# A change to a kernel

A Trainium2 kernel in Tile for eight cores. Each change is traced through the code before it is run; then its result is given, and at the end why.

## The inputs

From the reference program:

~~~python
kernel_name = 'mk_seq_preln_d1_jaxref_r8_2bed22'
~~~

The reference program's inputs, by name, type and shape, before any split over the cores:

~~~text
L0_attn_x: bfloat16 [2, 2048, 128]
L0_attn_in_proj_w: bfloat16 [128, 512]
L0_attn_conv_w: bfloat16 [256, 4]
L0_attn_conv_b: bfloat16 [256]
L0_attn_x_proj_w: bfloat16 [256, 40]
L0_attn_dt_proj_w: bfloat16 [8, 256]
L0_attn_dt_proj_b: bfloat16 [256]
L0_attn_A_log: bfloat16 [256, 16]
L0_attn_D: bfloat16 [256]
L0_attn_out_proj_w: bfloat16 [256, 128]
L0_attn_ln_g: bfloat16 [128]
L0_attn_ln_b: bfloat16 [128]
L0_ffn_centroids: bfloat16 [8, 128]
L0_ffn_gamma: bfloat16 [8, 128]
L0_ffn_beta: bfloat16 [8, 128]
L0_ffn_W1: bfloat16 [8, 512, 128]
L0_ffn_b1: bfloat16 [8, 512]
L0_ffn_W2: bfloat16 [8, 128, 512]
L0_ffn_b2: bfloat16 [8, 128]
~~~

## The kernel

This version passes the check below.

~~~python
from concourse import mybir
import concourse.bass as bass
F32 = mybir.dt.float32
BF = mybir.dt.bfloat16
U32 = mybir.dt.uint32
AF = mybir.ActivationFunctionType
OP = mybir.AluOpType
RG = [list(range(8))]
NCH = 4
TC = 512
TL = 64
PAD = 32
EPS = 1e-5
NEG = -1e30
DLY = 2
LOOK = 4
def input_shard_spec():
    return {
        "L0_attn_dt_proj_w": (None, "core_b"),
        "L0_attn_dt_proj_b": ("core_b",),
        "L0_attn_A_log": ("core_b", "hbm"),
        "L0_attn_D": ("core_b",),
    }
def kernel(tc, ins, outs):
    nc = tc.nc
    V, S, G, PE, SY = nc.vector, nc.scalar, nc.gpsimd, nc.tensor, nc.sync
    I = {k[3:]: v[tuple(slice(None) for _ in v.shape)] for k, v in ins.items()}
    out = outs[0][:, :, :]
    from contextlib import ExitStack
    with ExitStack() as st:
        P = st.enter_context(tc.sbuf_pool(name="const", bufs=1))
        W = st.enter_context(tc.sbuf_pool(name="work", bufs=2))
        DR = st.enter_context(tc.tile_pool(name="dr", bufs=1, space=bass.MemoryType.DRAM))
        PJ = st.enter_context(tc.psum_pool(name="pj", bufs=3))
        YP = st.enter_context(tc.psum_pool(name="yp", bufs=1))
        TR = st.enter_context(tc.psum_pool(name="tr", bufs=1))
        HP = st.enter_context(tc.psum_pool(name="hp", bufs=2))
        MO = st.enter_context(tc.psum_pool(name="mo", bufs=1))
        xb = P.tile([128, PAD + NCH * TC], BF, name="xb")
        wt = P.tile([128, 8, 1024], BF, name="wt")
        ys = P.tile([128, NCH, 8, TL], BF, name="ys")
        yr = P.tile([128, NCH, 8, TL], BF, name="yr")
        fs_ = P.tile([128, NCH, 128], BF, name="fs_")
        fin = P.tile([128, NCH, 8, 128], BF, name="fin")
        st.enter_context(tc.manual_schedule())
        cc = st.enter_context(tc.collective(replica_groups=RG, shared_outs=[xb[:, PAD:], wt[:], yr[:], fin[:]], sems=3 * NCH + 1))
        SX, SW, SYR, SF = cc.sems[0:NCH], cc.sems[NCH], cc.sems[NCH + 1:2 * NCH + 1], cc.sems[2 * NCH + 1:3 * NCH + 1]
        one = P.tile([128, 1], F32, name="one")
        G.memset(one[:], 1.0)
        idf = P.tile([128, 128], F32, name="idf")
        G.memset(idf[:], 1.0)
        G.affine_select(out=idf[:], in_=idf[:], compare_op=OP.is_equal, fill=0.0, base=0,
                        pattern=[[-1, 128]], channel_multiplier=1)
        nh = P.tile([128, 8], F32, name="nh")
        G.memset(nh[:], -0.5)
        iot = P.tile([128, 8], F32, name="iot")
        iou = P.tile([128, 8], mybir.dt.int32, name="iou")
        G.iota(iou[:], pattern=[[1, 8]], base=0, channel_multiplier=0)
        mb = P.tile([128, 8, 512], BF, name="mb")
        ohT = [P.tile([128, 128], BF, name=f"ohT{k}") for k in range(2)]
        nid = P.tile([8, 8], F32, name="nid")
        pidg = G.partition_id()
        gb = (pidg >> 1) & 1
        go = 1 - gb
        G.tensor_scalar(nid[:], idf[0:8, 0:8], 1.0, -NEG, OP.subtract, OP.mult)
        for t in ohT:
            G.memset(t[:], 0.0)
        G.memset(mb[:], 0.0)
        x0 = P.tile([128, 2, 4, 128], BF, name="x0")
        xv0 = I["attn_x"].rearrange("b (c k p) d -> b c p k d", c=NCH, k=4)
        SY.dma_start(out=x0[:, 0], in_=xv0[0, 0])
        SY.dma_start(out=x0[:, 1], in_=xv0[1, 0])
        pid = SY.partition_id()
        rowa = P.tile([4, 128], BF, name="rowa")
        rows = P.tile([32, 128], BF, name="rows")
        V.memset(rows[:], 0.0)
        alog = P.tile([128, 8], BF, name="alog")
        S.dma_start(out=alog[:], in_=I["attn_A_log"][:, :])
        S.dma_start(out=rowa[0:1, :], in_=I["attn_ln_g"].unsqueeze(0))
        S.dma_start(out=rowa[1:2, :], in_=I["attn_ln_b"].unsqueeze(0))
        S.dma_start(out=rowa[2:4, :], in_=I["attn_conv_b"].rearrange("(b d) -> b d", b=2))
        ip = P.tile([128, 2, 2, 128], BF, name="ip")
        SY.dma_start(out=ip[:].rearrange("p z b d -> p (z b d)"), in_=I["attn_in_proj_w"][:, :])
        cwb = P.tile([128, 2, 512], BF, name="cwb")
        S.dma_start(out=cwb[:].rearrange("p b f -> p (b f)"),
                    in_=I["attn_conv_w"].rearrange("d k -> (d k)").unsqueeze(0).broadcast_to((128, 1024)))
        am = P.tile([128, 8], F32, name="am")
        S.activation(am[:], alog[:], AF.Exp)
        S.activation(one[:], one[:], AF.Sqrt)
        wx = P.tile([128, 2, 40], BF, name="wx")
        SY.dma_start(out=wx[:], in_=I["attn_x_proj_w"].rearrange("(b d) c -> d b c", b=2))
        xt = P.tile([128, NCH, 128], BF, name="xt")
        xv = I["attn_x"].rearrange("b (c r t) d -> b r t c d", c=NCH, r=8)
        SY.dma_start(out=xt[0:64, :, :], in_=xv[0, bass.ds(pid, 1)].squeeze(0))
        SY.dma_start(out=xt[64:128, :, :], in_=xv[1, bass.ds(pid, 1)].squeeze(0))
        dtw = P.tile([8, 128], BF, name="dtw")
        SY.dma_start(out=dtw[:], in_=I["attn_dt_proj_w"][:, :])
        w1r = P.tile([128, 4, 128], BF, name="w1r")
        SY.dma_start(out=w1r[:], in_=I["ffn_W1"][bass.ds(pid, 1)].squeeze(0).rearrange("(k f) d -> f k d", k=4))
        w2r = P.tile([128, 512], BF, name="w2r")
        SY.dma_start(out=w2r[:], in_=I["ffn_W2"][bass.ds(pid, 1)].squeeze(0))
        b1t = P.tile([8, 512], BF, name="b1t")
        SY.dma_start(out=b1t[:], in_=I["ffn_b1"][:, :])
        SY.dma_start(out=rows[4:5, :], in_=I["attn_dt_proj_b"].unsqueeze(0))
        SY.dma_start(out=rows[5:6, :], in_=I["attn_D"].unsqueeze(0))
        SY.dma_start(out=rows[6:14, :], in_=I["ffn_gamma"][:, :])
        SY.dma_start(out=rows[14:22, :], in_=I["ffn_beta"][:, :])
        SY.dma_start(out=rows[22:30, :], in_=I["ffn_centroids"][:, :])
        wo = P.tile([128, 2, 128], BF, name="wo")
        SY.dma_start(out=wo[:], in_=I["attn_out_proj_w"].rearrange("(b d) m -> d b m", b=2))
        b2 = P.tile([128, 128], BF, name="b2")
        V.memset(b2[:], 0.0)
        SY.dma_start(out=b2[0:8, :], in_=I["ffn_b2"][:, :])
        idb = P.tile([128, 128], BF, name="idb")
        wrm = P.tile([128, 512], BF, name="wrm")
        V.memset(wrm[:], 0.0)
        V.memset(xb[:, 0:PAD], 0.0)
        V.tensor_copy(idb[:], idf[:])
        pidv = V.partition_id()
        va = (pidv >> 2) & 1
        vb = (pidv >> 1) & 1
        vo = 1 - vb
        vh = pidv & 1
        def warm(k):
            for _ in range(k):
                w = PJ.tile([128, 512], F32, name="wps", tag="pj")
                PE.matmul(w[:], wrm[:, 0:128], wrm[:], start=True, stop=True)
        def lnstat(src, name):
            st6 = P.tile([128, 4, 6], F32, name="st" + name)
            mv = P.tile([128, 4, 2], F32, name="mv" + name)
            for c in range(4):
                V.bn_stats(st6[:, c, :], src[:, c, :])
            for c in range(4):
                V.bn_aggr(mv[:, c, :], st6[:, c, :])
            rs = P.tile([128, 2, 4], F32, name="rs" + name)
            V.tensor_scalar(rs[:, 0, :], mv[:, :, 1], 1.0 + EPS, EPS * EPS, OP.mult, OP.add)
            V.tensor_scalar(rs[:, 1, :], mv[:, :, 1], EPS, None, OP.add)
            return mv, rs
        warm(18)
        pa = P.tile([128, 4], F32, name="pa")
        pps0 = TR.tile([128, 4], BF, name="pps0", tag="tr")
        PE.transpose(pps0[:], rowa[:], idb[0:4, 0:4])
        xh = P.tile([128, 4, 128], F32, name="xh")
        x0o = x0[:, bass.ds(va, 1)].squeeze(1)
        mv0, rs0 = lnstat(x0o, "a")
        rq0 = P.tile([128, 2, 4], F32, name="rq0")
        S.activation(rq0[:], rs0[:], AF.Sqrt)
        S.activation(one[:], one[:], AF.Silu)
        wk = P.tile([128, 2, 4, 128], BF, name="wk")
        for j, v in ((0, gb), (1, go)):
            G.tensor_tensor(wk[:, j, :, :], ip[:, 0, bass.ds(v, 1), :].broadcast_to((128, 4, 128)),
                            cwb[:, bass.ds(v, 1), :].squeeze(1).rearrange("p (d k) -> p k d", k=4), OP.mult)
        rr0 = P.tile([128, 2, 4], F32, name="rr0")
        V.reciprocal(rr0[:], rq0[:])
        tph = [PJ.tile([128, 256], F32, name="tp", tag="pj") for _ in range(2)]
        for k in range(4):
            V.tensor_scalar(xh[:, k, :], x0o[:, k, :], mv0[:, k, 0:1], rr0[:, 0, k:k + 1], OP.subtract, OP.mult)
            PE.transpose(tph[k // 2][:, (k % 2) * 128:(k % 2 + 1) * 128], xh[:, k, :], idf[:])
        V.tensor_copy(pa[:], pps0[:])
        LNG, LNB = pa[:, 0:1], pa[:, 1:2]
        V.tensor_scalar(xb[:, PAD:PAD + 256], tph[0][:], LNG, LNB, OP.mult, OP.add)
        S.activation(xb[:, PAD + 256:PAD + 512], tph[1][:], AF.Identity, scale=LNG, bias=LNB)
        CB = P.tile([128, 2], F32, name="cb")
        V.tensor_copy(CB[:, 0:1], pa[:, 2:4][:, bass.ds(vb, 1)])
        V.tensor_copy(CB[:, 1:2], pa[:, 2:4][:, bass.ds(vo, 1)])
        mv, rsb = lnstat(xt, "b")
        rr = P.tile([128, 2, 4], F32, name="rr")
        G.tensor_tensor(rr[:].rearrange("p a c -> p (a c)"), rsb[:].rearrange("p a c -> p (a c)"), nh[:], OP.pow)
        for e in range(8):
            G.tensor_scalar(mb[0:8, e, :], b1t[:], idf[0:8, e:e + 1], nid[:, e:e + 1], OP.mult, OP.add)
        xs = P.tile([128, NCH, 2, 4, TL], BF, name="xs")
        tpx = TR.tile([128, 3, 128], F32, name="tpx", tag="tr")
        def xn_send():
            for c in range(1, NCH):
                V.tensor_scalar(xh[:, c, :], xt[:, c, :], mv[:, c, 0:1], rr[:, 0, c:c + 1], OP.subtract, OP.mult)
                PE.transpose(tpx[:, c - 1, :], xh[:, c, :], idf[:])
            for c in range(1, NCH):
                src = tpx[:, c - 1, :].rearrange("p (a t) -> p a t", a=2).unsqueeze(2).broadcast_to((128, 2, 4, TL))
                V.tensor_scalar(xs[:, c], src, LNG, LNB, OP.mult, OP.add)
                dst = xb[:, PAD + c * TC:PAD + (c + 1) * TC].rearrange("p (r t) -> p r t", r=8)
                inc = cc.remote_dma_broadcast_einops(dst, xs[:, c].rearrange("p a x t -> p (a x) t"), remote_sem=SX[c],
                                                     rearrange="R p S f -> S p R f")
                cc.wait_inc(SX[c], inc, acquire=[xb[:, PAD + c * TC:PAD + (c + 1) * TC]])
        ddg = P.tile([128, 128], BF, name="ddg")
        dh = P.tile([128, 1], F32, name="dh")
        sel = P.tile([16, 8, 128], BF, name="sel")
        wz = P.tile([128, 128], BF, name="wz")
        avg = P.tile([128, 128], F32, name="avg")
        cen = P.tile([128, 8], F32, name="cen")
        def early_params():
            V.tensor_copy(sel[:], idb[0:16, 0:8].unsqueeze(2).broadcast_to((16, 8, 128)))
            V.tensor_copy(wz[:], ip[:, 1, bass.ds(vb, 1), :].squeeze(1))
        def late_params():
            V.tensor_scalar(dh[:], DD, 0.5, None, OP.mult)
            V.tensor_scalar(ddg[:], idb[:], dh[:], None, OP.mult)
            V.tensor_copy(iot[:], iou[:])
            V.memset(avg[:], 1.0 / 128)
            cm = TR.tile([128, 8], F32, name="cm", tag="tr")
            PE.matmul(cm[:], avg[:], CEN, start=True, stop=True)
            V.tensor_tensor(cen[:], CEN, cm[:], OP.subtract)
        uo = P.tile([128, NCH, TC], BF, name="uo")
        ux = P.tile([128, NCH, TC], BF, name="ux")
        zs = P.tile([128, NCH, TC], F32, name="zs")
        dbc = P.tile([16, NCH, TC], BF, name="dbc")
        de = P.tile([128, NCH, TC], F32, name="de")
        du = P.tile([128, NCH, TC], BF, name="du")
        xv1 = P.tile([128, NCH, 128], F32, name="xv1")
        def conv(c, s):
            dst = (uo, ux)[s]
            ps = PJ.tile([128, TC], F32, name="ps", tag="pj")
            for k in range(4):
                o = PAD + c * TC - 3 + k
                PE.matmul(ps[:], wk[:, s, k, :], xb[:, o:o + TC], start=(k == 0), stop=(k == 3))
            S.activation(dst[:, c, :], ps[:], AF.Silu, bias=CB[:, s:s + 1])
        def zproj(c):
            ps = PJ.tile([128, TC], F32, name="ps", tag="pj")
            PE.matmul(ps[:], wz[:], xb[:, PAD + c * TC:PAD + (c + 1) * TC], start=True, stop=True)
            S.activation(zs[:, c, :], ps[:], AF.Silu)
        dps = {}
        def dtproj(c):
            ps = PJ.tile([128, TC], F32, name="psd", tag="pj")
            for i, (x, s, j) in enumerate(((uo, 0, 0), (uo, 0, 1), (ux, 1, 0), (ux, 1, 1))):
                PE.matmul(ps[:], wd[:, j, s, :], x[:, c, :], start=(i == 0), stop=(i == 3))
            dps[c] = ps
        def xproj(c):
            ps = PJ.tile([16, TC], F32, name="psx", tag="pj")
            PE.matmul(ps[:], wxx[:, 0, 8:24], uo[:, c, :], start=True, stop=False)
            PE.matmul(ps[:], wxx[:, 1, 8:24], ux[:, c, :], start=False, stop=True)
            if c == 0:
                V.tensor_copy(dbc[:, c, :], ps[:])
            else:
                S.activation(dbc[:, c, :], ps[:], AF.Copy)
        def softplus(c):
            S.activation(de[:, c, :], dps[c][:], AF.Softplus, bias=DTB)
            (V if c <= 1 else G).tensor_tensor(du[:, c, :], de[:, c, :], uo[:, c, :], OP.mult)
        bc = {}
        scr = {}
        def bstore(c):
            scr[c] = DR.tile([16, TC], BF, name=f"scr{c}")
            SY.dma_start(out=scr[c][:], in_=dbc[:, c, :])
        def bload(c, *parts):
            for s in parts:
                bc[c, s] = W.tile([128, 4, TC], BF, name=f"bc{s}")
                SY.dma_start(out=bc[c, s][:], in_=scr[c][s * 4:s * 4 + 4, :].unsqueeze(0).broadcast_to((128, 4, TC)))
        das, hh, yps = {}, {}, {}
        def expo(c, n):
            da = W.tile([128, TC], F32, name="da", bufs=8)
            S.activation(da[:], de[:, c, :], AF.Exp, scale=am[:, n:n + 1])
            das[c, n] = da
        bps = {}
        def bsel(n):
            bps[n] = HP.tile([128, TC], F32, name="bp", tag="hp")
            PE.matmul(bps[n][:], sel[:, n, :], dbc[:, 0, :], start=True, stop=True)
        dbs = {}
        def dbu(c, n):
            db = W.tile([128, TC], BF, name="db", bufs=4)
            V.tensor_tensor(db[:], du[:, c, :], bps[n][:] if c == 0 and n < 4 else bc[c, n // 4][:, n % 4, :], OP.mult)
            dbs[c, n] = db
        def scan(c, n):
            h = W.tile([128, TC], BF, name="h", bufs=12)
            q = W.tile([128, TC], BF, name="q", bufs=8)
            init = 0.0 if c == 0 else hh[c - 1, n][:, TC - 1:TC]
            V.tensor_tensor_scan(h[:], das[c, n][:], dbs[c, n][:], init, OP.mult, OP.add)
            hh[c, n] = h
            G.tensor_tensor(q[:], h[:], bc[c, 2 + n // 4][:, n % 4, :], OP.mult)
            qs[c, n] = q
        qs = {}
        def acc(i):
            c, n = i // 8, i % 8
            if n == 0:
                yps[c] = YP.tile([128, TC], F32, name="yp")
                PE.matmul(yps[c][:], ddg[:], uo[:, c, :], start=True, stop=False)
            PE.matmul(yps[c][:], idb[:], qs[c, n][:], start=False, stop=(n == 7))
        def yout(c):
            V.tensor_tensor(ys[:, c].rearrange("p s t -> p (s t)"), yps[c][:], zs[:, c, :], OP.mult)
            inc = cc.remote_dma_broadcast_einops(yr[:, c], ys[:, c], remote_sem=SYR[c], rearrange="R p S f -> S p R f")
            cc.wait_inc(SYR[c], inc, acquire=[yr[:, c]])
        m = {}
        def moe_steps(c):
            d = m[c] = {}
            t = lambda name, sh, dt=F32: d.setdefault(name, W.tile(sh, dt, name=name))
            def proj():
                d["po"] = TR.tile([128, 128], F32, name="po", tag="tr")
                for a in range(2):
                    for k in range(4):
                        PE.matmul(d["po"][a * 64:(a + 1) * 64, :], yr[:, c, 4 * a + k, :], wo[:, k // 2, :], start=(k == 0), stop=(k == 3))
                V.tensor_tensor(t("x1", [128, 128])[:], d["po"][:], xv1[:, c, :], OP.add)
                tp = TR.tile([128, 128], F32, name="tpf", tag="tr")
                PE.transpose(tp[:], d["x1"][:], idf[:])
                S.activation(t("xT", [128, 128])[:], tp[:], AF.Copy)
                d["sc"] = TR.tile([128, 8], F32, name="sc", tag="tr")
                PE.matmul(d["sc"][:], d["xT"][:], cen[:], start=True, stop=True)
            def stats():
                V.bn_stats(t("s6", [128, 6])[:], d["x1"][:])
            def aggr():
                V.bn_aggr(t("m2", [128, 2])[:], d["s6"][:])
            def var():
                r2, m2 = t("r2", [128, 2]), d["m2"]
                V.tensor_scalar(r2[:, 0:1], m2[:, 1:2], 1.0 + EPS, EPS * EPS, OP.mult, OP.add)
                V.tensor_scalar(r2[:, 1:2], m2[:, 1:2], EPS, None, OP.add)
                G.tensor_tensor(t("r3", [128, 2])[:], r2[:], nh[:, 0:2], OP.pow)
            def norm():
                x1, m2, r3 = d["x1"], d["m2"], d["r3"]
                V.tensor_scalar(t("f", [128, 128])[:], x1[:], m2[:, 0:1], r3[:, 1:2], OP.subtract, OP.mult)
                V.tensor_scalar(t("fb", [128, 128], BF)[:], x1[:], m2[:, 0:1], r3[:, 0:1], OP.subtract, OP.mult)
                fbp = PJ.tile([128, 128], BF, name="fbp", tag="pj")
                PE.transpose(fbp[:], d["fb"][:], idb[:])
                S.activation(t("fbT", [128, 128], BF)[:], fbp[:], AF.Copy)
                he = t("he", [128, 8, 128], BF)
                for e in range(8):
                    k = 0 if c < NCH - 1 else (0, 1, 1, 2)[e % 4]
                    if k == 0:
                        S.activation(he[:, e, :], d["fbT"][:], AF.Identity, scale=GAM[:, e:e + 1], bias=BET[:, e:e + 1])
                    else:
                        (V, G)[k - 1].tensor_scalar(he[:, e, :], d["fbT"][:], GAM[:, e:e + 1], BET[:, e:e + 1], OP.mult, OP.add)
            def resid():
                V.tensor_tensor(d["x1"][:], d["x1"][:], d["f"][:], OP.add)
            def top():
                V.tensor_copy(t("scs", [128, 8])[:], d["sc"][:])
                V.max(t("mx", [128, 8])[:], d["scs"][:])
            def gate():
                V.tensor_scalar(t("al", [128, 1])[:], d["mx"][:, 0:1], d["r3"][:, 1:2], None, OP.mult)
                S.activation(d["al"][:], d["al"][:], AF.Exp, scale=-1.0)
            def topi():
                V.max_index(t("ix", [128, 8], U32)[:], d["mx"][:], d["scs"][:])
            def idx():
                V.tensor_copy(t("ixf", [128, 1])[:], d["ix"][:, 0:1])
            def onehot():
                V.tensor_scalar(t("oh", [128, 8], BF)[:], iot[:], d["ixf"][:], None, OP.is_equal)
                ohp = PJ.tile([8, 128], BF, name="ohp", tag="pj")
                PE.transpose(ohp[:], d["oh"][:], idb[:])
                S.activation(ohT[c % 2][0:8, :], ohp[:], AF.Copy)
                t("hd", [128, 32, 128], BF)
            def gate0():
                V.tensor_scalar(d["al"][:], d["al"][:], 1.0, None, OP.add)
            def gate1():
                V.reciprocal(d["al"][:], d["al"][:])
            e = lambda *ks: (lambda: [m5(c, k) for k in ks])
            if c == NCH - 1:
                for f in (proj, stats, top, aggr, topi, var, idx, onehot, norm, resid, gate, gate0, gate1):
                    f()
                return {0: [e(k) for k in range(9)] + [lambda: m6(c)]}
            return {6: [proj], 7: [stats], 8: [aggr], 9: [var, top], 10: [topi], 11: [idx, norm], 12: [onehot], 13: [resid, gate], 14: [gate0],
                    15: [gate1, e(0)], 16: [e(1)], 17: [e(2)], 18: [e(3)], 19: [e(4)], 20: [e(5)], 21: [e(6)],
                    22: [e(7)], 23: [e(8)], 24: [lambda: m6(c)]}
        def m5(c, e):
            d = m[c]
            if e < 8:
                hp = HP.tile([128, 4, 128], F32, name="hp", tag="hp")
                for k in range(4):
                    PE.matmul(hp[:, k, :], wt[:, e, k * 128:(k + 1) * 128], d["he"][:, e, :], start=True, stop=False)
                    PE.matmul(hp[:, k, :], mb[:, e, k * 128:(k + 1) * 128], ohT[c % 2][:], start=False, stop=True)
                S.activation(d["hd"][:, e * 4:e * 4 + 4, :], hp[:], AF.Relu)
            if e == 0:
                d["mo"] = MO.tile([128, 128], F32, name="mop")
                PE.matmul(d["mo"][:], ohT[c % 2][:], b2[:], start=True, stop=False)
            else:
                for j in range(4 * (e - 1), 4 * e):
                    PE.matmul(d["mo"][:], d["hd"][:, j, :], wt[:, e - 1, 512 + (j % 4) * 128:512 + (j % 4 + 1) * 128],
                              start=False, stop=(j == 31))
        ov = out.rearrange("b (c r t) d -> c b t r d", c=NCH, r=8)
        def m6(c):
            d = m[c]
            V.scalar_tensor_tensor(fs_[:, c, :], d["mo"][:], d["al"][:], d["x1"][:], OP.mult, OP.add)
            inc = cc.remote_dma_broadcast_einops(fin[:, c], fs_[:, c], remote_sem=SF[c], repeat="R p f -> S p R f")
            cc.wait_inc(SF[c], inc, acquire=[fin[:, c]])
            for b in range(2):
                (SY, S)[b if c == NCH - 1 else 0].dma_start(out=ov[c, b], in_=fin[b * 64:(b + 1) * 64, c])
        wn = P.tile([128, 1024], BF, name="wn")
        def weights():
            for j, src in ((0, [w1r[:, k, :] for k in range(4)]), (1, [w2r[:, k * 128:(k + 1) * 128] for k in range(4)])):
                t1 = TR.tile([128, 512], BF, name="t1", tag="tr")
                for k in range(4):
                    PE.transpose(t1[:, k * 128:(k + 1) * 128], src[k], idb[:])
                V.tensor_copy(wn[:, j * 512:(j + 1) * 512], t1[:])
        def weights_send():
            inc = cc.remote_dma_broadcast_einops(wt[:], wn[:], remote_sem=SW, repeat="R p f -> S p R f")
            cc.wait_inc(SW, inc, acquire=[wt[:]])
        def xres(c):
            V.tensor_scalar(xv1[:, c, :], xt[:, c, :], mv[:, c, 0:1], rr[:, 1, c:c + 1], OP.subtract, OP.mult)
            G.tensor_tensor(xv1[:, c, :], xv1[:, c, :], xt[:, c, :], OP.add)
        conv(0, 0)
        conv(0, 1)
        wxx = P.tile([128, 2, 24], BF, name="wxx")
        for s, v in ((0, vb), (1, vo)):
            V.tensor_copy(wxx[:, s, 0:8], wx[:, bass.ds(v, 1), 0:8].squeeze(1))
            V.tensor_copy(wxx[:, s, 8:24].rearrange("p (s n) -> p s n", s=2),
                          wx[:, bass.ds(v, 1), 8:40].squeeze(1).rearrange("p (s h n) -> p s h n", s=2, h=2)[:, :, bass.ds(vh, 1), :].squeeze(2))
        wdT = P.tile([8, 2, 128], BF, name="wdT")
        wdp = PJ.tile([8, 2, 128], BF, name="wdp", tag="pj")
        for s in range(2):
            PE.transpose(wdp[:, s, :], wxx[:, s, 0:8], idb[:])
        V.tensor_copy(wdT[:], wdp[:])
        wdq = PJ.tile([128, 2, 128], F32, name="wdq", tag="pj")
        for s in range(2):
            PE.matmul(wdq[:, s, :], wdT[:, s, :], dtw[:], start=True, stop=True)
        wd = P.tile([128, 2, 2, 128], BF, name="wd")
        V.tensor_copy(wd[:, 0], wdq[:])
        V.tensor_tensor(wd[:, 1], wdq[:], wd[:, 0], OP.subtract)
        V.tensor_scalar(am[:], am[:], -1.0, None, OP.mult)
        pc = P.tile([128, 32], F32, name="pc")
        pps = TR.tile([128, 32], BF, name="pps", tag="tr")
        PE.transpose(pps[:], rows[:], idb[0:32, 0:32])
        V.tensor_copy(pc[:], pps[:])
        DTB, DD = pc[:, 4:5], pc[:, 5:6]
        GAM, BET, CEN = pc[:, 6:14], pc[:, 14:22], pc[:, 22:30]
        dtproj(0)
        xproj(0)
        bstore(0)
        bload(0, 2, 1, 3)
        early_params()
        bsel(0)
        bsel(1)
        softplus(0)
        for n in range(8):
            expo(0, n)
        dbu(0, 0)
        xn_send()
        late_params()
        block = [lambda: (bsel(2), conv(1, 0)), lambda: (bsel(3), conv(1, 1), weights()),
                 lambda: (zproj(0), conv(2, 0), xproj(1), bstore(1), bload(1, 0, 2, 1, 3)), lambda: (conv(2, 1), zproj(1)),
                 lambda: (conv(3, 0), conv(3, 1), xproj(2), bstore(2)), lambda: (zproj(2), zproj(3), xproj(3), bstore(3)),
                 lambda: (dtproj(1), softplus(1), dtproj(2), softplus(2)),
                 lambda: (dtproj(3), softplus(3), [expo(1, k) for k in range(LOOK)])]
        order = {4: (0,), 5: (1, 2), 6: (3, 4), 7: (5,)}
        steps = {}
        def moe(slot):
            for p in range(NCH):
                if p in steps:
                    for f in steps[p].get(slot - 16 * (p + 1), ()):
                        f()
        for c in range(NCH):
            if c > 0:
                steps[c - 1] = moe_steps(c - 1)
            for n in range(8):
                i = c * 8 + n
                last = c == 0 and n == 7
                if i + 1 < NCH * 8 and not last:
                    dbu((i + 1) // 8, (i + 1) % 8)
                moe(2 * i)
                scan(c, n)
                if c == 0:
                    block[n]()
                    for k in order.get(n, ()):
                        acc(k)
                    if n >= 4:
                        xres(n - 4)
                else:
                    acc(i - DLY)
                    if i + LOOK < NCH * 8:
                        expo((i + LOOK) // 8, (i + LOOK) % 8)
                    if n == 1:
                        yout(c - 1)
                        if c == 1:
                            weights_send()
                    if 1 < c and n == 2:
                        bload(c, 1)
                    if 1 < c and n == 3:
                        bload(c, 3)
                    if n == 5 and c + 1 < NCH:
                        bload(c + 1, 0)
                    if n == 6 and c + 1 < NCH:
                        bload(c + 1, 2)
                if last:
                    dbu(1, 0)
                moe(2 * i + 1)
        for i in range(NCH * 8 - DLY, NCH * 8):
            acc(i)
        yout(NCH - 1)
        for i in range(2 * NCH * 8, 2 * NCH * 8 + 16):
            moe(i)
        for f in moe_steps(NCH - 1)[0]:
            f()
~~~

## The check

Each version is built for the chip and then run in the instruction-level simulator with its race detector on. The run must end, and the outputs must be finite and agree with the reference within bounds. A version can fail by a data race, a semaphore race, a deadlock, NaN or inf, wrong values, a read of memory that it has not written, or a refusal by the build. The simulator fills memory that was never written with NaN and refuses most reads of bytes that still belong to an earlier tile. Tile gives a tile its slot at its first write; tiles of one tag take their slots in the order in which the code first writes them, while other ready work may be reordered; a deadlock over slots is found when the kernel is built.

## Change 1, to the kernel above

~~~diff
--- before.py
+++ after.py
@@ -53,8 +53,7 @@
                         pattern=[[-1, 128]], channel_multiplier=1)
         nh = P.tile([128, 8], F32, name="nh")
         G.memset(nh[:], -0.5)
-        iot = P.tile([128, 8], F32, name="iot")
-        iou = P.tile([128, 8], mybir.dt.int32, name="iou")
+        iou = P.tile([128, 8], U32, name="iou")
         G.iota(iou[:], pattern=[[1, 8]], base=0, channel_multiplier=0)
         mb = P.tile([128, 8, 512], BF, name="mb")
         ohT = [P.tile([128, 128], BF, name=f"ohT{k}") for k in range(2)]
@@ -65,62 +64,63 @@
         G.tensor_scalar(nid[:], idf[0:8, 0:8], 1.0, -NEG, OP.subtract, OP.mult)
         for t in ohT:
             G.memset(t[:], 0.0)
-        G.memset(mb[:], 0.0)
+        G.memset(mb[:, 0:4, :], 0.0)
         x0 = P.tile([128, 2, 4, 128], BF, name="x0")
         xv0 = I["attn_x"].rearrange("b (c k p) d -> b c p k d", c=NCH, k=4)
         SY.dma_start(out=x0[:, 0], in_=xv0[0, 0])
         SY.dma_start(out=x0[:, 1], in_=xv0[1, 0])
-        pid = SY.partition_id()
-        rowa = P.tile([4, 128], BF, name="rowa")
-        rows = P.tile([32, 128], BF, name="rows")
-        V.memset(rows[:], 0.0)
+        rowa = P.tile([6, 128], BF, name="rowa")
+        rows = P.tile([24, 128], BF, name="rows")
         alog = P.tile([128, 8], BF, name="alog")
-        S.dma_start(out=alog[:], in_=I["attn_A_log"][:, :])
+        cwb = P.tile([128, 2, 512], BF, name="cwb")
+        dtw = P.tile([8, 128], BF, name="dtw")
+        ip = P.tile([128, 2, 2, 128], BF, name="ip")
+        wx = P.tile([128, 2, 40], BF, name="wx")
+        S.dma_start(out=cwb[:].rearrange("p b f -> p (b f)"),
+                    in_=I["attn_conv_w"].rearrange("d k -> (d k)").unsqueeze(0).broadcast_to((128, 1024)))
         S.dma_start(out=rowa[0:1, :], in_=I["attn_ln_g"].unsqueeze(0))
         S.dma_start(out=rowa[1:2, :], in_=I["attn_ln_b"].unsqueeze(0))
         S.dma_start(out=rowa[2:4, :], in_=I["attn_conv_b"].rearrange("(b d) -> b d", b=2))
-        ip = P.tile([128, 2, 2, 128], BF, name="ip")
+        S.dma_start(out=rowa[4:5, :], in_=I["attn_dt_proj_b"].unsqueeze(0))
+        S.dma_start(out=rowa[5:6, :], in_=I["attn_D"].unsqueeze(0))
+        S.dma_start(out=dtw[:], in_=I["attn_dt_proj_w"][:, :])
+        SY.dma_start(out=wx[:], in_=I["attn_x_proj_w"].rearrange("(b d) c -> d b c", b=2))
         SY.dma_start(out=ip[:].rearrange("p z b d -> p (z b d)"), in_=I["attn_in_proj_w"][:, :])
-        cwb = P.tile([128, 2, 512], BF, name="cwb")
-        S.dma_start(out=cwb[:].rearrange("p b f -> p (b f)"),
-                    in_=I["attn_conv_w"].rearrange("d k -> (d k)").unsqueeze(0).broadcast_to((128, 1024)))
-        am = P.tile([128, 8], F32, name="am")
-        S.activation(am[:], alog[:], AF.Exp)
-        S.activation(one[:], one[:], AF.Sqrt)
-        wx = P.tile([128, 2, 40], BF, name="wx")
-        SY.dma_start(out=wx[:], in_=I["attn_x_proj_w"].rearrange("(b d) c -> d b c", b=2))
+        pid = SY.partition_id()
         xt = P.tile([128, NCH, 128], BF, name="xt")
         xv = I["attn_x"].rearrange("b (c r t) d -> b r t c d", c=NCH, r=8)
         SY.dma_start(out=xt[0:64, :, :], in_=xv[0, bass.ds(pid, 1)].squeeze(0))
         SY.dma_start(out=xt[64:128, :, :], in_=xv[1, bass.ds(pid, 1)].squeeze(0))
-        dtw = P.tile([8, 128], BF, name="dtw")
-        SY.dma_start(out=dtw[:], in_=I["attn_dt_proj_w"][:, :])
+        SY.dma_start(out=alog[:], in_=I["attn_A_log"][:, :])
         w1r = P.tile([128, 4, 128], BF, name="w1r")
         SY.dma_start(out=w1r[:], in_=I["ffn_W1"][bass.ds(pid, 1)].squeeze(0).rearrange("(k f) d -> f k d", k=4))
         w2r = P.tile([128, 512], BF, name="w2r")
         SY.dma_start(out=w2r[:], in_=I["ffn_W2"][bass.ds(pid, 1)].squeeze(0))
         b1t = P.tile([8, 512], BF, name="b1t")
         SY.dma_start(out=b1t[:], in_=I["ffn_b1"][:, :])
-        SY.dma_start(out=rows[4:5, :], in_=I["attn_dt_proj_b"].unsqueeze(0))
-        SY.dma_start(out=rows[5:6, :], in_=I["attn_D"].unsqueeze(0))
-        SY.dma_start(out=rows[6:14, :], in_=I["ffn_gamma"][:, :])
-        SY.dma_start(out=rows[14:22, :], in_=I["ffn_beta"][:, :])
-        SY.dma_start(out=rows[22:30, :], in_=I["ffn_centroids"][:, :])
+        SY.dma_start(out=rows[0:8, :], in_=I["ffn_gamma"][:, :])
+        SY.dma_start(out=rows[8:16, :], in_=I["ffn_beta"][:, :])
+        SY.dma_start(out=rows[16:24, :], in_=I["ffn_centroids"][:, :])
         wo = P.tile([128, 2, 128], BF, name="wo")
         SY.dma_start(out=wo[:], in_=I["attn_out_proj_w"].rearrange("(b d) m -> d b m", b=2))
         b2 = P.tile([128, 128], BF, name="b2")
+        wrm = P.tile([128, 512], BF, name="wrm")
+        V.memset(wrm[:], 0.0)
         V.memset(b2[:], 0.0)
         SY.dma_start(out=b2[0:8, :], in_=I["ffn_b2"][:, :])
         idb = P.tile([128, 128], BF, name="idb")
-        wrm = P.tile([128, 512], BF, name="wrm")
-        V.memset(wrm[:], 0.0)
+        sel = P.tile([16, 8, 128], BF, name="sel")
+        avg = P.tile([128, 128], F32, name="avg")
         V.memset(xb[:, 0:PAD], 0.0)
+        V.memset(avg[:], 1.0 / 128)
         V.tensor_copy(idb[:], idf[:])
         pidv = V.partition_id()
         va = (pidv >> 2) & 1
         vb = (pidv >> 1) & 1
         vo = 1 - vb
         vh = pidv & 1
+        V.tensor_copy(sel[:], idb[0:16, 0:8].unsqueeze(2).broadcast_to((16, 8, 128)))
+        S.activation(one[:], one[:], AF.Sqrt)
         def warm(k):
             for _ in range(k):
                 w = PJ.tile([128, 512], F32, name="wps", tag="pj")
@@ -136,20 +136,31 @@
             V.tensor_scalar(rs[:, 0, :], mv[:, :, 1], 1.0 + EPS, EPS * EPS, OP.mult, OP.add)
             V.tensor_scalar(rs[:, 1, :], mv[:, :, 1], EPS, None, OP.add)
             return mv, rs
-        warm(18)
-        pa = P.tile([128, 4], F32, name="pa")
-        pps0 = TR.tile([128, 4], BF, name="pps0", tag="tr")
-        PE.transpose(pps0[:], rowa[:], idb[0:4, 0:4])
+        warm(16)
+        pa = P.tile([128, 6], F32, name="pa")
+        pps0 = TR.tile([128, 6], BF, name="pps0", tag="tr")
+        PE.transpose(pps0[:], rowa[:], idb[0:6, 0:6])
         xh = P.tile([128, 4, 128], F32, name="xh")
         x0o = x0[:, bass.ds(va, 1)].squeeze(1)
         mv0, rs0 = lnstat(x0o, "a")
         rq0 = P.tile([128, 2, 4], F32, name="rq0")
         S.activation(rq0[:], rs0[:], AF.Sqrt)
+        am = P.tile([128, 8], F32, name="am")
+        S.activation(am[:], alog[:], AF.Exp)
         S.activation(one[:], one[:], AF.Silu)
         wk = P.tile([128, 2, 4, 128], BF, name="wk")
         for j, v in ((0, gb), (1, go)):
             G.tensor_tensor(wk[:, j, :, :], ip[:, 0, bass.ds(v, 1), :].broadcast_to((128, 4, 128)),
                             cwb[:, bass.ds(v, 1), :].squeeze(1).rearrange("p (d k) -> p k d", k=4), OP.mult)
+        wxx = P.tile([128, 2, 24], BF, name="wxx")
+        for s, v in ((0, vb), (1, vo)):
+            V.tensor_copy(wxx[:, s, 0:8], wx[:, bass.ds(v, 1), 0:8].squeeze(1))
+            V.tensor_copy(wxx[:, s, 8:24].rearrange("p (s n) -> p s n", s=2),
+                          wx[:, bass.ds(v, 1), 8:40].squeeze(1).rearrange("p (s h n) -> p s h n", s=2, h=2)[:, :, bass.ds(vh, 1), :].squeeze(2))
+        wdT = P.tile([8, 2, 128], BF, name="wdT")
+        wdp = HP.tile([8, 2, 128], BF, name="wdp", tag="hp")
+        for s in range(2):
+            PE.transpose(wdp[:, s, :], wxx[:, s, 0:8], idb[:])
         rr0 = P.tile([128, 2, 4], F32, name="rr0")
         V.reciprocal(rr0[:], rq0[:])
         tph = [PJ.tile([128, 256], F32, name="tp", tag="pj") for _ in range(2)]
@@ -157,44 +168,54 @@
             V.tensor_scalar(xh[:, k, :], x0o[:, k, :], mv0[:, k, 0:1], rr0[:, 0, k:k + 1], OP.subtract, OP.mult)
             PE.transpose(tph[k // 2][:, (k % 2) * 128:(k % 2 + 1) * 128], xh[:, k, :], idf[:])
         V.tensor_copy(pa[:], pps0[:])
-        LNG, LNB = pa[:, 0:1], pa[:, 1:2]
+        LNG, LNB, DTB, DD = pa[:, 0:1], pa[:, 1:2], pa[:, 4:5], pa[:, 5:6]
+        V.tensor_copy(wdT[:], wdp[:])
         V.tensor_scalar(xb[:, PAD:PAD + 256], tph[0][:], LNG, LNB, OP.mult, OP.add)
         S.activation(xb[:, PAD + 256:PAD + 512], tph[1][:], AF.Identity, scale=LNG, bias=LNB)
         CB = P.tile([128, 2], F32, name="cb")
         V.tensor_copy(CB[:, 0:1], pa[:, 2:4][:, bass.ds(vb, 1)])
         V.tensor_copy(CB[:, 1:2], pa[:, 2:4][:, bass.ds(vo, 1)])
+        wdq = HP.tile([128, 2, 128], F32, name="wdq", tag="hp")
+        for s in range(2):
+            PE.matmul(wdq[:, s, :], wdT[:, s, :], dtw[:], start=True, stop=True)
+        wd = P.tile([128, 2, 2, 128], BF, name="wd")
+        V.tensor_copy(wd[:, 0], wdq[:])
+        V.tensor_tensor(wd[:, 1], wdq[:], wd[:, 0], OP.subtract)
         mv, rsb = lnstat(xt, "b")
         rr = P.tile([128, 2, 4], F32, name="rr")
         G.tensor_tensor(rr[:].rearrange("p a c -> p (a c)"), rsb[:].rearrange("p a c -> p (a c)"), nh[:], OP.pow)
-        for e in range(8):
-            G.tensor_scalar(mb[0:8, e, :], b1t[:], idf[0:8, e:e + 1], nid[:, e:e + 1], OP.mult, OP.add)
+        G.memset(mb[:, 4:8, :], 0.0)
+        def mbrow(*es):
+            for e in es:
+                G.tensor_scalar(mb[0:8, e, :], b1t[:], idf[0:8, e:e + 1], nid[:, e:e + 1], OP.mult, OP.add)
+        mbrow(0, 1, 2)
+        V.tensor_scalar(am[:], am[:], -1.0, None, OP.mult)
+        wz = P.tile([128, 128], BF, name="wz")
+        V.tensor_copy(wz[:], ip[:, 1, bass.ds(vb, 1), :].squeeze(1))
         xs = P.tile([128, NCH, 2, 4, TL], BF, name="xs")
-        tpx = TR.tile([128, 3, 128], F32, name="tpx", tag="tr")
-        def xn_send():
+        tpx = MO.tile([128, 3, 128], F32, name="tpx", tag="mop")
+        def xn_prep():
             for c in range(1, NCH):
                 V.tensor_scalar(xh[:, c, :], xt[:, c, :], mv[:, c, 0:1], rr[:, 0, c:c + 1], OP.subtract, OP.mult)
                 PE.transpose(tpx[:, c - 1, :], xh[:, c, :], idf[:])
-            for c in range(1, NCH):
-                src = tpx[:, c - 1, :].rearrange("p (a t) -> p a t", a=2).unsqueeze(2).broadcast_to((128, 2, 4, TL))
-                V.tensor_scalar(xs[:, c], src, LNG, LNB, OP.mult, OP.add)
-                dst = xb[:, PAD + c * TC:PAD + (c + 1) * TC].rearrange("p (r t) -> p r t", r=8)
-                inc = cc.remote_dma_broadcast_einops(dst, xs[:, c].rearrange("p a x t -> p (a x) t"), remote_sem=SX[c],
-                                                     rearrange="R p S f -> S p R f")
-                cc.wait_inc(SX[c], inc, acquire=[xb[:, PAD + c * TC:PAD + (c + 1) * TC]])
+        def xn_send(c):
+            src = tpx[:, c - 1, :].rearrange("p (a t) -> p a t", a=2).unsqueeze(2).broadcast_to((128, 2, 4, TL))
+            V.tensor_scalar(xs[:, c], src, LNG, LNB, OP.mult, OP.add)
+            dst = xb[:, PAD + c * TC:PAD + (c + 1) * TC].rearrange("p (r t) -> p r t", r=8)
+            inc = cc.remote_dma_broadcast_einops(dst, xs[:, c].rearrange("p a x t -> p (a x) t"), remote_sem=SX[c],
+                                                 rearrange="R p S f -> S p R f")
+            cc.wait_inc(SX[c], inc, acquire=[xb[:, PAD + c * TC:PAD + (c + 1) * TC]])
         ddg = P.tile([128, 128], BF, name="ddg")
         dh = P.tile([128, 1], F32, name="dh")
-        sel = P.tile([16, 8, 128], BF, name="sel")
-        wz = P.tile([128, 128], BF, name="wz")
-        avg = P.tile([128, 128], F32, name="avg")
         cen = P.tile([128, 8], F32, name="cen")
-        def early_params():
-            V.tensor_copy(sel[:], idb[0:16, 0:8].unsqueeze(2).broadcast_to((16, 8, 128)))
-            V.tensor_copy(wz[:], ip[:, 1, bass.ds(vb, 1), :].squeeze(1))
+        pc = P.tile([128, 24], F32, name="pc")
+        GAM, BET, CEN = pc[:, 0:8], pc[:, 8:16], pc[:, 16:24]
         def late_params():
             V.tensor_scalar(dh[:], DD, 0.5, None, OP.mult)
             V.tensor_scalar(ddg[:], idb[:], dh[:], None, OP.mult)
-            V.tensor_copy(iot[:], iou[:])
-            V.memset(avg[:], 1.0 / 128)
+            pps = TR.tile([128, 24], BF, name="pps", tag="tr")
+            PE.transpose(pps[:], rows[:], idb[0:24, 0:24])
+            V.tensor_copy(pc[:], pps[:])
             cm = TR.tile([128, 8], F32, name="cm", tag="tr")
             PE.matmul(cm[:], avg[:], CEN, start=True, stop=True)
             V.tensor_tensor(cen[:], CEN, cm[:], OP.subtract)
@@ -238,10 +259,13 @@
         def bstore(c):
             scr[c] = DR.tile([16, TC], BF, name=f"scr{c}")
             SY.dma_start(out=scr[c][:], in_=dbc[:, c, :])
-        def bload(c, *parts):
+        def bload(c, *parts, after=None):
             for s in parts:
                 bc[c, s] = W.tile([128, 4, TC], BF, name=f"bc{s}")
-                SY.dma_start(out=bc[c, s][:], in_=scr[c][s * 4:s * 4 + 4, :].unsqueeze(0).broadcast_to((128, 4, TC)))
+                ld = SY.dma_start(out=bc[c, s][:], in_=scr[c][s * 4:s * 4 + 4, :].unsqueeze(0).broadcast_to((128, 4, TC)))
+                if after is not None:
+                    tc.add_manual_dep(ld.ins, after.ins.name, mybir.DependencyInfo(mybir.DependencyClass.Sync, mybir.DependencyReason.DATA),
+                                      reason="keeps the DMA queues free for the exchange")
         das, hh, yps = {}, {}, {}
         def expo(c, n):
             da = W.tile([128, TC], F32, name="da", bufs=8)
@@ -260,11 +284,11 @@
             h = W.tile([128, TC], BF, name="h", bufs=12)
             q = W.tile([128, TC], BF, name="q", bufs=8)
             init = 0.0 if c == 0 else hh[c - 1, n][:, TC - 1:TC]
-            V.tensor_tensor_scan(h[:], das[c, n][:], dbs[c, n][:], init, OP.mult, OP.add)
+            si[c, n] = V.tensor_tensor_scan(h[:], das[c, n][:], dbs[c, n][:], init, OP.mult, OP.add)
             hh[c, n] = h
             G.tensor_tensor(q[:], h[:], bc[c, 2 + n // 4][:, n % 4, :], OP.mult)
             qs[c, n] = q
-        qs = {}
+        qs, si = {}, {}
         def acc(i):
             c, n = i // 8, i % 8
             if n == 0:
@@ -323,10 +347,8 @@
                 S.activation(d["al"][:], d["al"][:], AF.Exp, scale=-1.0)
             def topi():
                 V.max_index(t("ix", [128, 8], U32)[:], d["mx"][:], d["scs"][:])
-            def idx():
-                V.tensor_copy(t("ixf", [128, 1])[:], d["ix"][:, 0:1])
             def onehot():
-                V.tensor_scalar(t("oh", [128, 8], BF)[:], iot[:], d["ixf"][:], None, OP.is_equal)
+                V.tensor_tensor(t("oh", [128, 8], BF)[:], iou[:], d["ix"][:, 0:1].broadcast_to((128, 8)), OP.is_equal)
                 ohp = PJ.tile([8, 128], BF, name="ohp", tag="pj")
                 PE.transpose(ohp[:], d["oh"][:], idb[:])
                 S.activation(ohT[c % 2][0:8, :], ohp[:], AF.Copy)
@@ -337,10 +359,10 @@
                 V.reciprocal(d["al"][:], d["al"][:])
             e = lambda *ks: (lambda: [m5(c, k) for k in ks])
             if c == NCH - 1:
-                for f in (proj, stats, top, aggr, topi, var, idx, onehot, norm, resid, gate, gate0, gate1):
+                for f in (proj, stats, top, aggr, topi, var, onehot, norm, resid, gate, gate0, gate1):
                     f()
                 return {0: [e(k) for k in range(9)] + [lambda: m6(c)]}
-            return {6: [proj], 7: [stats], 8: [aggr], 9: [var, top], 10: [topi], 11: [idx, norm], 12: [onehot], 13: [resid, gate], 14: [gate0],
+            return {6: [proj], 7: [stats], 8: [aggr], 9: [var, top], 10: [topi], 11: [norm], 12: [onehot], 13: [resid, gate], 14: [gate0],
                     15: [gate1, e(0)], 16: [e(1)], 17: [e(2)], 18: [e(3)], 19: [e(4)], 20: [e(5)], 21: [e(6)],
                     22: [e(7)], 23: [e(8)], 24: [lambda: m6(c)]}
         def m5(c, e):
@@ -352,7 +374,7 @@
                     PE.matmul(hp[:, k, :], mb[:, e, k * 128:(k + 1) * 128], ohT[c % 2][:], start=False, stop=True)
                 S.activation(d["hd"][:, e * 4:e * 4 + 4, :], hp[:], AF.Relu)
             if e == 0:
-                d["mo"] = MO.tile([128, 128], F32, name="mop")
+                d["mo"] = MO.tile([128, 128], F32, name="mop", tag="mop")
                 PE.matmul(d["mo"][:], ohT[c % 2][:], b2[:], start=True, stop=False)
             else:
                 for j in range(4 * (e - 1), 4 * e):
@@ -381,44 +403,23 @@
             G.tensor_tensor(xv1[:, c, :], xv1[:, c, :], xt[:, c, :], OP.add)
         conv(0, 0)
         conv(0, 1)
-        wxx = P.tile([128, 2, 24], BF, name="wxx")
-        for s, v in ((0, vb), (1, vo)):
-            V.tensor_copy(wxx[:, s, 0:8], wx[:, bass.ds(v, 1), 0:8].squeeze(1))
-            V.tensor_copy(wxx[:, s, 8:24].rearrange("p (s n) -> p s n", s=2),
-                          wx[:, bass.ds(v, 1), 8:40].squeeze(1).rearrange("p (s h n) -> p s h n", s=2, h=2)[:, :, bass.ds(vh, 1), :].squeeze(2))
-        wdT = P.tile([8, 2, 128], BF, name="wdT")
-        wdp = PJ.tile([8, 2, 128], BF, name="wdp", tag="pj")
-        for s in range(2):
-            PE.transpose(wdp[:, s, :], wxx[:, s, 0:8], idb[:])
-        V.tensor_copy(wdT[:], wdp[:])
-        wdq = PJ.tile([128, 2, 128], F32, name="wdq", tag="pj")
-        for s in range(2):
-            PE.matmul(wdq[:, s, :], wdT[:, s, :], dtw[:], start=True, stop=True)
-        wd = P.tile([128, 2, 2, 128], BF, name="wd")
-        V.tensor_copy(wd[:, 0], wdq[:])
-        V.tensor_tensor(wd[:, 1], wdq[:], wd[:, 0], OP.subtract)
-        V.tensor_scalar(am[:], am[:], -1.0, None, OP.mult)
-        pc = P.tile([128, 32], F32, name="pc")
-        pps = TR.tile([128, 32], BF, name="pps", tag="tr")
-        PE.transpose(pps[:], rows[:], idb[0:32, 0:32])
-        V.tensor_copy(pc[:], pps[:])
-        DTB, DD = pc[:, 4:5], pc[:, 5:6]
-        GAM, BET, CEN = pc[:, 6:14], pc[:, 14:22], pc[:, 22:30]
+        S.activation(one[:], one[:], AF.Softplus)
         dtproj(0)
+        xn_prep()
         xproj(0)
         bstore(0)
-        bload(0, 2, 1, 3)
-        early_params()
+        bload(0, 2, 1)
         bsel(0)
         bsel(1)
         softplus(0)
         for n in range(8):
             expo(0, n)
-        dbu(0, 0)
-        xn_send()
+        xn_send(1)
+        mbrow(3, 4)
+        weights()
         late_params()
-        block = [lambda: (bsel(2), conv(1, 0)), lambda: (bsel(3), conv(1, 1), weights()),
-                 lambda: (zproj(0), conv(2, 0), xproj(1), bstore(1), bload(1, 0, 2, 1, 3)), lambda: (conv(2, 1), zproj(1)),
+        block = [lambda: (bsel(2), conv(1, 0)), lambda: (bsel(3), conv(1, 1), zproj(0)),
+                 lambda: (conv(2, 0), xproj(1), bstore(1)), lambda: (bload(0, 3), bload(1, 0, 2, 1, 3), conv(2, 1), zproj(1)),
                  lambda: (conv(3, 0), conv(3, 1), xproj(2), bstore(2)), lambda: (zproj(2), zproj(3), xproj(3), bstore(3)),
                  lambda: (dtproj(1), softplus(1), dtproj(2), softplus(2)),
                  lambda: (dtproj(3), softplus(3), [expo(1, k) for k in range(LOOK)])]
@@ -429,6 +430,7 @@
                 if p in steps:
                     for f in steps[p].get(slot - 16 * (p + 1), ()):
                         f()
+        dbu(0, 0)
         for c in range(NCH):
             if c > 0:
                 steps[c - 1] = moe_steps(c - 1)
@@ -438,6 +440,11 @@
                 if i + 1 < NCH * 8 and not last:
                     dbu((i + 1) // 8, (i + 1) % 8)
                 moe(2 * i)
+                if i == 0:
+                    xn_send(2)
+                    xn_send(3)
+                    weights_send()
+                    mbrow(5, 6, 7)
                 scan(c, n)
                 if c == 0:
                     block[n]()
@@ -451,16 +458,8 @@
                         expo((i + LOOK) // 8, (i + LOOK) % 8)
                     if n == 1:
                         yout(c - 1)
-                        if c == 1:
-                            weights_send()
-                    if 1 < c and n == 2:
-                        bload(c, 1)
-                    if 1 < c and n == 3:
-                        bload(c, 3)
-                    if n == 5 and c + 1 < NCH:
-                        bload(c + 1, 0)
-                    if n == 6 and c + 1 < NCH:
-                        bload(c + 1, 2)
+                    if 2 <= n < 6 and c + 1 < NCH:
+                        bload(c + 1, (0, 2, 1, 3)[n - 2], after=si[c, n])
                 if last:
                     dbu(1, 0)
                 moe(2 * i + 1)
~~~

### Trace

1. Hunks, in order.
- `iot` is removed and `iou` becomes U32.
- `mb` is cleared in two halves.
- Loads are reordered. `rowa` grows to 6 rows and `rows` shrinks to 24, with its memset removed.
- `avg` and `sel` move earlier, the `one` Sqrt moves later, and `warm(16)` replaces `warm(18)`.
- `pa`/`pps0` become 6 wide. `am` is made after `rq0`.
- `wxx`, `wdT`, `wdp`, `wdq` and `wd` move before the first conv, with PSUM tag `hp` in place of `pj`.
- `mbrow` splits the bias rows. `wz` is copied early.
- `tpx` moves from TR tag `tr` to MO tag `mop`. `xn_send` splits into `xn_prep` and `xn_send(c)`.
- `pc`/`pps` become 24 wide, inside `late_params`.
- `bload` gains `after`, and `si` records the scans.
- `idx` is removed, and `onehot` uses `tensor_tensor`.
- `mo` gets tag `mop`. `weights`, `weights_send`, `dbu(0, 0)`, `zproj(0)` and the bloads move.

2. `iou` and `onehot`. Who still reads `iot` or `ixf`? The copy in `late_params` and the `idx` function are gone, and both step tables drop `idx`. The new line compares `iou[:]` (U32, 0..7) with `d["ix"][:, 0:1].broadcast_to((128, 8))` (U32) and writes BF. The Trainium skill's VectorE page says integers are converted to fp32, exact below 2^24, so 0..7 compare exactly. Both inputs are in SBUF and start at partition 0, so the two-quadrant hold and hang rule is not met. `topi` at slot 10 writes `ix` before `onehot` at 12, and in the last chunk `topi` also precedes it. Whether iota accepts a U32 output is not stated; the bit patterns 0..7 equal the int32 ones. A small build risk remains.

3. `mb`. Is any part accumulated or read unwritten? `G.memset(mb[:, 0:4, :])` and later `G.memset(mb[:, 4:8, :])` cover e=0..7. Rows are 0,1,2, then 3,4, then 5,6,7 at i=0. Each comes after its half's memset in code order. The first `m5` reader is at slot 31, so i=15. All eight rows are written by then.

4. `rowa` and `rows`. `rowa` rows 0, 1, 2:4, 4 and 5 are each loaded, so all six are filled; `idb[0:6, 0:6]` matches. The output is 6 BF elements, an even unit-step run, legal for the pairwise transpose write. `rows` 0:8, 8:16 and 16:24 fill all 24, so no memset is needed. `idb[0:24, 0:24]` gives 24 columns. The slices `pc[:, 0:8]`, `[8:16]` and `[16:24]` match gamma, beta and centroids. `DTB` and `DD` are `pa` columns 4 and 5, which are rows 4 and 5 of `rowa`. `pa` is copied before `softplus(0)` and `late_params`.

5. `am`. `alog` is now loaded on SY, and `S.activation(am[:], alog[:], AF.Exp)` follows it in the code. The single `-1.0` multiply comes before every `expo`. `one` is only overwritten and feeds nothing.

6. HP slots (2). `wdp` takes A and `wdq` takes B. `V.tensor_copy(wdT[:], wdp[:])` releases A, and the `wd[:, 1]` subtract releases B. `bsel(0)` takes A and `bsel(1)` takes B. Does `bsel(2)` in `block[0]` deadlock now that `dbu(0, 0)` moved later? `dbu(0, 0)` stands before the loop, and at i=0 `dbu(0, 1)` is issued before `block[0]`. So A is free for `bsel(2)` and B is free for `bsel(3)`. `dbu(0, 2)` comes at i=1, after `bsel(2)`; `dbu(0, 3)` comes at i=2, after `bsel(3)`. Then `m5` tiles follow. No cycle.

7. The `wd` chain. `wxx` needs `wx`, `vb`, `vo` and `vh`, all defined above. The PE transposes into `wdp` precede the `tph` transposes. V writes `wxx` before `rr0`, and G's `wk` waits on neither. The two `wdq` matmuls are each start and stop, in disjoint columns, so the second clearing the bank's bits loses nothing. The subtract has one PSUM input and one SBUF input, which is legal.

8. TR slot (1): `pps0`, `t1`, `t1`, `pps`, `cm`, then `po`, `tpf`, `sc`. `pps0` is read into `pa` before `weights()`. Each `t1` is copied to `wn` before the next is written. `pc` is copied before `cm` is computed, and `cen` reads `cm`. `sc` is held from slot 6 to 9 of a chunk, and no other TR tile is first written there. In the passing code `weights()` sat in `block[1]`; now it is even earlier. `w1r`, `w2r` and `idb` are written before it.

9. MO slot (1). `tpx` is 3*128*4 = 1536 bytes, so one bank. It is written in `xn_prep`, and its last readers are `xn_send(2)` and `xn_send(3)` at i=0. The first `mop` matmul is at slot 31 with start=True, after those readers. The PSUM total stays 3+1+1+2+1 = 8 banks. The V reads follow the PE writes of the same tile, a bank-tracked pair.

10. Does PE stall in a cycle at `xn_prep`? V's `xh` needs `rr` from G, which needs `rsb` from V, issued earlier. `mbrow(0, 1, 2)` stands after `rr` on G and needs only a load. The `xh` rewrite follows the first transposes. PE holds `psd` in PJ meanwhile, and `softplus(0)` reads it; of three PJ slots, `psx` takes one conv slot already read by S. V issues the `xh` work before the `dbc` copy, so the order agrees.

11. Exchange. `xn_send(1)` precedes the loop; 2, 3 and `weights_send` sit at i=0. Each uses its own `SX[c]` or `SW`, and the order is the same on every core. Could one core wait before sending something its peer needs first? A wait follows its own send, and the send's inputs (`tpx`, `wn`) come from earlier instructions. `conv(1, 0)` reads xb from PAD+509, the tail of chunk 0 plus chunk 1, after SX[1]. `conv(2, 0)` in `block[2]` comes after SX[2]. `wt` has no local writer or earlier reader. `xs[:, c]` is written once.

12. B/C loads. For c=0: bc2 and bc1 are loaded before the loop, and `bload(0, 3)` in `block[3]` precedes scan(0,4), the first to read `bc[0, 3]`. `dbu(0, 4)` at i=3 reads `bc[0, 1]`, which is present. `bload(1, ...)` in `block[3]` follows `bstore(1)` in `block[2]`, and `xproj(1)` there follows both `conv(1, ·)`. For c=1, n=2..5 load (2,0), (2,2), (2,1), (2,3), reusing slots of chunk 0, or a free one for bc0. (2,1) at i=12 needs `dbu(0, 4..7)` and (2,3) at i=13 needs q(0,4..7), both already issued. For c=2, (3,1) at i=20 needs `dbu(1, 4..7)`, issued by i=14. Consumers: `dbu(2, 0)` is at i=15, after i=10. For c=3 none is loaded.

13. The added dependency. Is its direction load-after-scan? The described form makes the edge run from the later instruction to the earlier one, as with the block that queues instructions behind one. `ld.ins` names `si[c, n]`, a scan issued just before, so the load waits on it. That scan needs bc of chunk c, never the load of c+1. Later SY work (out DMAs) only starts later. No cycle.

14. `zproj(0)` in `block[1]` needs `wz`, written early, and `zs[:, 0]` is read by `yout(0)` at i=9. `ddg` is written before `acc(0)` at n=4. `sel` is written before `bsel(0)`, `avg` before `cm`.

15. Weighing. No ordering, slot or value fault stands. The riskiest new access is the reuse of the one MO bank by `tpx` and `mo`, closed by `xn_send(3)` at i=0 ahead of the first `mop` write at slot 31. Residual risk lies in U32 iota/compare and in the builder's handling of the manual edge. The forecast is a pass.

Verdict before the run: it passes the check (chance of passing: 84 in 100).

### Result

The version passed the check.

## Why change 1 passed

A near version deadlocked:

~~~text
concourse.bass_interp.DeadlockException: Deadlock detected!
Tile t1_386 (needed by I-387, InstMatmult from kernel.py::396) is waiting for a slot of tag 'tr' of pool 'tr' (bufs=1); all of that tag's slots are held by tpx_312.
If the tiles on a line above must be live at the same time, raise bufs= for their tag or give some of them another tag.
Core 0, ins I-388, InstMatmult from kernel.py::396 deadlocked waiting for instruction I-387, InstMatmult from kernel.py::396 to start in instruction I-388
Core 0, ins I-389, InstMatmult from kernel.py::396 deadlocked waiting for instruction I-387, InstMatmult from kernel.py::396 to start in instruction I-389
[cut]
~~~

From that version to this one:

~~~diff
--- before.py
+++ after.py
@@ -194,5 +194,5 @@
         V.tensor_copy(wz[:], ip[:, 1, bass.ds(vb, 1), :].squeeze(1))
         xs = P.tile([128, NCH, 2, 4, TL], BF, name="xs")
-        tpx = TR.tile([128, 3, 128], F32, name="tpx", tag="tr")
+        tpx = MO.tile([128, 3, 128], F32, name="tpx", tag="mop")
         def xn_prep():
             for c in range(1, NCH):
@@ -375,5 +375,5 @@
                 S.activation(d["hd"][:, e * 4:e * 4 + 4, :], hp[:], AF.Relu)
             if e == 0:
-                d["mo"] = MO.tile([128, 128], F32, name="mop")
+                d["mo"] = MO.tile([128, 128], F32, name="mop", tag="mop")
                 PE.matmul(d["mo"][:], ohT[c % 2][:], b2[:], start=True, stop=False)
             else:
~~~

The place that could most easily have broken is the long life of `tpx`. It is written in `xn_prep()`, but its last two readers, `xn_send(2)` and `xn_send(3)`, now stand at i=0. Between them and the writes stands `weights()`, which takes two `t1` tiles with `tag="tr"` from a pool of one buffer.

In the near version `tpx` held that buffer. The message says so: `t1_386` waits for a slot of tag 'tr', held by `tpx_312`. The rest of the cycle is likely, as the printed part names only PE instructions. The copy of `t1` into `wn` stands on V ahead of the remaining reads of `tpx`, so those reads wait for the copy, the copy for the transposes, and the transposes for the reads' release.

`tpx = MO.tile([128, 3, 128], F32, name="tpx", tag="mop")` removes the shared slot. MO also has one buffer, but its next tile, `mo`, is first written at slot 31 (i=15), long after i=0. Both tiles carry `tag="mop"`, so they share that one bank, and PSUM stays at 3+1+1+2+1 = 8 banks.

The deciding rule is that a slot is freed only after all of its tile's accessors, with manual order kept on each engine. The message shows the slot wait; the code shows the order.

The trace in hindsight. The forecast was right. Steps 8 and 9 decided it: the TR sequence no longer contains `tpx`, and its MO bank is released at i=0, before slot 31. Step 8 did not say that leaving `tpx` in TR would block `t1`, the hazard the near version shows. Step 13 rested on a guess about the direction of the manual edge; the pass shows that the build and simulator accept it, not which way it runs. The pass also settles the doubt over a U32 iota and compare for this checker; the chip was not run.

To carry over. When a helper is split so that some reads of a PSUM tile move later, list every tile of the same tag first written between its write and its new last read. With one buffer and manual order kept on each engine, an earlier instruction on the reader's engine that needs such a tile closes a cycle.
